# A change to a kernel

A Trainium2 kernel in raw Bass. Each change is traced through the code before it is run; then its result is given, and at the end why.

## The inputs

The reference program's inputs, by name, type and shape:

~~~text
x: float32 [3125, 64]
src: int32 [100000]
dst: int32 [100000]
edge_attr_2: float32 [100000, 2]
L0_gnn_W1: float32 [64, 64]
L0_gnn_a_src1: float32 [64]
L0_gnn_a_dst1: float32 [64]
L0_gnn_b1: float32 [64]
L0_gnn_W2: float32 [64, 64]
L0_gnn_a_src2: float32 [64]
L0_gnn_a_dst2: float32 [64]
L0_gnn_b2: float32 [64]
L1_gnn_W_fc: float32 [64, 64]
L1_gnn_W_attn: float32 [1, 386]
L1_gnn_W_edge: float32 [2, 2]
L1_gnn_W_e2n: float32 [64, 2]
L1_gnn_W_m1: float32 [64, 64]
L1_gnn_W_m2: float32 [64, 64]
L2_gnn_Wk: float32 [2, 64, 64]
L2_gnn_bk: float32 [2, 64]
L2_gnn_Wq: float32 [2, 64, 64]
L2_gnn_bq: float32 [2, 64]
L2_gnn_Wv: float32 [2, 64, 64]
L2_gnn_bv: float32 [2, 64]
L2_gnn_Ws: float32 [2, 64, 64]
L2_gnn_bs: float32 [2, 64]
L2_gnn_bias: float32 [2, 64]
L2_gnn_gamma: float32 [2, 64]
L2_gnn_beta: float32 [2, 64]
L3_gnn_W1: float32 [64, 128]
L3_gnn_b1: float32 [64]
L3_gnn_W2: float32 [64, 64]
L3_gnn_b2: float32 [64]
~~~

## The kernel

This version passes the check below. Parts that the changes do not touch are left out, as marked.

~~~python
import concourse.bass as bass
from concourse import mybir
from contextlib import ExitStack
f32 = mybir.dt.float32
i32 = mybir.dt.int32
u32 = mybir.dt.uint32
bf16 = mybir.dt.bfloat16
ALU = mybir.AluOpType
ACT = mybir.ActivationFunctionType
AX = mybir.AxisListType
P = 128
N, E, D = 3125, 100000, 64
TILES = -(-N // P)
LASTN = N - (TILES - 1) * P
CHUNKS = -(-E // P)
LASTE = E - (CHUNKS - 1) * P
Q = 4
SPANS = -(-CHUNKS // Q)
U = 4
NG = -(-(SPANS + TILES - 1) // U) * U
KEPT = NG // 2
VB = -(-NG * Q // P)
VP = VB * P
REC = 6 * P
NF = 11
F_SRC, F_DREL, F_EREL, F_A0, F_A1, F_M, F_XW, F_SHI, F_W, F_SLO, F_S = range(NF)
WT = D + 1
WA = WT + 3
TW = [WT, WT, WT, 2 * D, 2 * D, D]
BIG = 1e30
LN_EPS = 1e-5
BN_EPS = 1e-5
class At:
    def __init__(self, c, i=None):
        self.c, self.i = c, i
    def times(self, m, a=0):
        return self.c * m + a if self.i is None else self.i * (m * U) + (self.c * m + a)
    def rounds(self, m, a=0):
        return (self.c // U) * m + a if self.i is None else self.i * m + ((self.c // U) * m + a)
    @property
    def slot(self):
        return self.c % U
    def par(self, n):
        return self.c % n
def steps(e, stages, count=NG):
    top = max(lag for lag, _ in stages)
    first = -(-(top + U) // U) * U
    def one(c, i=None):
        for lag, fn in stages:
            if i is not None or 0 <= c - lag < count:
                fn(At(c - lag, i))
    for s in range(first):
        one(s)
    rounds = (count - first) // U
    with e.Fori(0, rounds) as i:
        for k in range(U):
            one(first + k, i)
    for s in range(first + rounds * U, count + top):
        one(s)
def build(nc, A, out):
    ctx = ExitStack()
    with ctx, nc.allow_non_contiguous_dma(reason="small columns and transposed weights"):
        def sb(name, shape, dt=f32):
            return ctx.enter_context(nc.sbuf_tensor(name, shape, dt))
        def pb(name, shape, dt=f32):
            return ctx.enter_context(nc.psum_tensor(name, shape, dt))
        made = {}
        def sem(name):
            if name not in made:
                made[name] = ctx.enter_context(nc.semaphore(name))
            return made[name]
        class Own:
            def __init__(self, e, name):
                self.e, self.sem, self.n = e, sem(name), 0
            def done(self, ins):
                self.n += 1
                ins.then_inc(self.sem, 1)
            def wait(self):
                if self.n:
                    self.e.wait_ge(self.sem, self.n)
            def __call__(self, ins):
                self.done(ins)
                self.wait()
        def gate(e, who, s, val):
            if isinstance(val, int):
                if val > 0:
                    e.wait_ge(s, val)
            else:
                e.wait_ge(s, val)
                e.sem_inc(sem("passed_" + who), 1)
        def hold(e, s, val):
            if not isinstance(val, int) or val > 0:
                e.wait_ge(s, val)
        rec_d = nc.dram_tensor("rec_d", [CHUNKS + 1, REC], i32)
        rows_d = nc.dram_tensor("rows_d", [3, VP * P], bf16)
        tv_d = nc.dram_tensor("tv_d", [VB, P], i32)
        kept_d = nc.dram_tensor("kept_d", [KEPT, P, Q * WT], f32)
        tabs = [nc.dram_tensor(f"tab{k}_d", [TILES * P, w], f32) for k, w in enumerate(TW)]
        X = sb("X", [P, TILES, D])
        X1 = sb("X1", [P, TILES, D])
        TB = sb("TB", [P, TILES, 128])
        KF = sb("KF", [P, TILES, D])
        KS = sb("KS", [P, TILES, 3, D], bf16)
        ROOT = sb("ROOT", [P, TILES, D])
        ACC = sb("ACC", [P, TILES, WA])
        T1 = sb("T1", [P, TILES, D])
        T2 = sb("T2", [P, TILES, D])
        NV = sb("NV", [P, 8, TILES])
        XT = sb("XT", [D + 1, TILES * P])
        WAUG = [sb(f"WAUG{k}", [D + 1, w]) for k, w in enumerate([WT + 2] * 3 + [4 * D] * 2 + [2 * D])]
        WIN = sb("WIN", [D, 8, D])
        WTT = sb("WTT", [D, 6, D])
        W2T = sb("W2T", [D, D])
        AV = sb("AV", [D, 10])
        WE = sb("WE", [2, 2 + 1 + D])
        WES = sb("WES", [P, 2 + 2 * D])
        BIASR = sb("BIASR", [D + 1, 2, D])
        ROW = sb("ROW", [P, 7, D])
        UV = sb("UV", [P, 4, D])
        MU = sb("MU", [P, 2, D])
        MK = sb("MK", [P, 4, D])
        MK2 = sb("MK2", [P, 4, D])
        MK3 = sb("MK3", [P, 4, D])
        CONST = sb("CONST", [P, 1])
        BN = sb("BN", [P, 4, D])
        ident = sb("ident", [P, P])
        ones = sb("ones", [P, P])
        lastones = sb("lastones", [P, P])
        iotab = sb("iotab", [P, P], bf16)
        iotaf = sb("iotaf", [P, P])
        iopf = sb("iopf", [P, 1])
        FLD = sb("FLD", [P, NF, VP])
        TVR = sb("TVR", [1, VP], i32)
        AS = sb("AS", [P, TILES])
        ATB = sb("ATB", [P, 3, TILES], bf16)
        zeros = sb("zeros", [P, P])
        RSTV = sb("RSTV", [P, VB, P])
        ENDV = sb("ENDV", [P, VB, P])
        PM = sb("PM", [P, VB, P])
        SMK = sb("SMK", [P, VB, P])
        HASR = sb("HASR", [1, VP])
        HASE = sb("HASE", [1, VP])
        CINS = sb("CINS", [P, 2, VB])
        CNT = sb("CNT", [P, 2, TILES])
        prep = ExitStack()
        def tmp(name, shape, dt=f32):
            return prep.enter_context(nc.sbuf_tensor(name, shape, dt))
# ... lines 148 to 150 left out
        DST_I = flat(ROOT)[0:125, 0:E // 125].bitcast(i32)
        DST_F = flat(T1)[0:125, 0:E // 125]
        DST_J = flat(T2)[0:125, 0:E // 125]
        START = tmp("START", [P, 32])
        VT_F = tmp("VT_F", [P, 32])
        VT_I = tmp("VT_I", [P, 32], i32)
        VIO_I = tmp("VIO_I", [P, VB], i32)
        VIO = tmp("VIO", [P, VB])
        CMP = tmp("CMP", [P, VB, TILES - 1])
        TVP = tmp("TVP", [P, VB])
        TVPI = tmp("TVPI", [P, VB], i32)
        CVF = tmp("CVF", [P, VB])
        CVI = tmp("CVI", [P, VB], u32)
        RB = tmp("RB", [P, 3, VB, P], bf16)
        PADR = tmp("PADR", [1, REC + 1], i32)
        REC_S = flat(FLD)[:, 0:VB * REC].bitcast(i32).rearrange("p (v r) -> p v r", r=REC)
        VF = tmp("VF", [P, NF - 1, VB, P])
        prep.close()
        IDX = sb("IDX", [P, U, Q], u32)
        G = sb("G", [P, U, Q, 128])
        ROWB = sb("ROWB", [P, U, 2 * Q * P], bf16)
        OT = sb("OT", [P, 2, 2 * Q * P], bf16)
        OHC = sb("OHC", [P, 4, Q * P], bf16)
        OHN = OHC[:, 0:2, :].rearrange("p a (q i) -> p a q i", q=Q)
        RSTB = OHC[0:D, :, :]
        HIS = sb("HIS", [P, Q, TILES], bf16)
        THOT = sb("THOT", [P, 2, Q, TILES], bf16)
        PRD = sb("PRD", [P, Q, TILES])
        OEF = sb("OEF", [P, 2, Q * P])
        OEB = OEF[:, :, :].rearrange("p a w -> p (a w)")[:, 0:Q * P].bitcast(bf16).rearrange("p (a w) -> p a w", a=2)
        SO = sb("SO", [D, 2, Q * P])
        PR = sb("PR", [P, 2, Q, D])
        SG = sb("SG", [P, 2, Q, D])
        MSG = sb("MSG", [P, 2, Q, D])
        XR = [MSG[:, k, :, :].rearrange("p q d -> p (q d)") for k in range(2)]
        HT = sb("HT", [D, 2, Q * P])
        B = [pb(f"bank{k}", [P, 512]) for k in range(8)]
        block = ctx.enter_context(nc.Block())
        AP_ATT = ["L0a", "L0b", "L1"]
        x_t = A["x"]
        def tiled(ap):
            return ap.rearrange("(t p) w -> p t w", p=P)
        KINDS = ["A", "A", "A", "B", "B", "C"]
        NA_BEFORE = [0, 1, 2, 3, 3, 3]
        ROUNDS = NG // U
        def grp(n, g, per=1, a=0):
            return g.times(per, n * NG * per + per + a * per)
        def ring(n, g, per):
            return g.rounds(per, n * ROUNDS * per + per)
        GATP = [None, None, None, 0, 1, None]
        PREP = [None, None, None, 0, 1, 2]
        def rows_free(n, g, a):
            return {"A": ("picked", grp(n, g, a=a)), "B": ("msg_ready", grp(GATP[n] or 0, g, a=a)),
                    "C": ("pre_ready", grp(2, g, a=a))}[KINDS[n]]
        def direct(n, g):
            return KINDS[n] != "A" or g.c % 2 == 0
        def rows_in(n, g):
            if not direct(n, g):
                return f"kept_in{g.slot}", ring(n, g, 16)
            return f"rows_in{g.slot}", ring(n - 3 * (g.c % 2), g, 64)
        def idx_ready(n, g):
            return f"idx_ready{g.slot}", ring(n - 3 * (g.c % 2), g, 1)
        FILLS = [-(-(KEPT - s) // U) for s in range(U)]
        def ahead(n, g, per, a=0):
            return g.rounds(per, n * FILLS[g.slot] * per + per + a * per)
        def kept_all(e, n):
            for s in range(U):
                e.wait_ge(sem(f"kept_out{s}"), 16 * (n + 1) * FILLS[s])
# ... lines 219 to 221 left out
            def fetch(g, done):
                for q in range(Q):
                    e.indirect_dma_start(
                        out=G[:, g.slot, q, 0:w], out_offset=None, in_=tabs[n][:, :],
                        in_offset=bass.IndirectOffsetOnAxis(ap=IDX[:, g.slot, q:q + 1], axis=0),
                    ).then_inc(sem(done), 16)
            def fetch_ahead(g):
                gate(e, "pool", sem("ahead_idx_ready"), g.times(1, n * KEPT + 1))
                gate(e, "pool", sem(f"kept_out{g.slot}"), ahead(n, g, 16, a=-1))
                fetch(g, f"ahead_in{g.slot}")
            def gather(g):
                if direct(n, g):
                    ready, val = idx_ready(n, g)
                    gate(e, "pool", sem(ready), val)
                    fetch(g, f"rows_in{g.slot}")
# ... lines 237 to 240 left out
        def act_ahead(e, n):
            def indices(g):
                gate(e, "act", sem(f"ahead_in{g.slot}"), ahead(n, g, 64, a=-1))
                e.activation(IDX[:, g.slot, :], FLD[:, F_SRC, bass.ds(g.times(2 * Q, Q), Q)], ACT.Copy)\
                    .then_inc(sem("ahead_idx_ready"), 1)
            def keep(g):
                gate(e, "act", sem(f"ahead_in{g.slot}"), ahead(n, g, 64))
                e.dma_start(kept_d[bass.ds(g.times(1), 1), :, :].rearrange("o p (q w) -> p (o q) w", q=Q),
                            G[:, g.slot, :, 0:WT]).then_inc(sem(f"kept_out{g.slot}"), 16)
            steps(e, [(3, keep), (0, indices)], KEPT)
            for s in range(U):
                e.wait_ge(sem(f"ahead_in{s}"), 64 * (n + 1) * FILLS[s])
        def sp_kept(e, n):
            kept_all(e, n)
            def load(g):
                if not direct(n, g):
                    gate(e, "sp", sem("picked"), grp(n, g, a=-U))
                    e.dma_start(G[:, g.slot, :, 0:WT],
                                kept_d[bass.ds(half(g), 1), :, :].rearrange("o p (q w) -> p (o q) w", q=Q))\
                        .then_inc(sem(f"kept_in{g.slot}"), 16)
            steps(e, [(0, load)])
        def sp_stream(e, n):
            w = 2 if KINDS[n] == "A" else 1
            def load(g):
                gate(e, "sp", sem("ohT_ready"), grp(n, g, a=-U))
                at = bass.ds(g.times(Q * P), Q * P)
                e.dma_start(ROWB[:, g.slot, 0:w * Q * P].rearrange("p (r i) -> p r i", r=w),
                            rows_d[0:w, at].unsqueeze(0).to_broadcast([P, w, Q * P])).then_inc(sem(f"row_in{g.slot}"), 16)
                if KINDS[n] == "C":
                    gate(e, "sp", sem("scanned"), grp(0, g, a=-U))
                    e.dma_start(RSTB[:, g.slot, :].unsqueeze(1),
                                rows_d[2:3, at].unsqueeze(0).to_broadcast([D, 1, Q * P])).then_inc(sem(f"reset_in{g.slot}"), 16)
            steps(e, [(0, load)])
        def dve_hot(e, n):
            w = 2 * Q * P if KINDS[n] == "A" else Q * P
            used = ("scores_on_pe", n) if KINDS[n] == "A" else ("spread_on_pe", PREP[n])
            def hot(g):
                gate(e, "dve", sem(used[0]), grp(used[1], g, a=-2))
                hold(e, sem(f"row_in{g.slot}"), ring(n, g, 16))
                e.tensor_scalar(OT[:, g.par(2), 0:w], ROWB[:, g.slot, 0:w], iopf[:, :], None, ALU.is_equal)\
                    .then_inc(sem("ohT_ready"), 1)
            return hot
        def half(g):
            return g.c // 2 if g.i is None else g.i * (U // 2) + g.c // 2
        def tile_of(e, g):
            return e.value_load(TVR[0:1, bass.ds(g.times(Q), 1)], min_val=0, max_val=TILES - 1)
        def pe_scores(e, n):
            e.wait_ge(sem("parts_ready"), n + 1)
            def fn(g):
                bank = B[g.par(2)]
                t = tile_of(e, g)
                gate(e, "pe", sem("ohT_ready"), grp(n, g))
                gate(e, "pe", sem("score_read"), grp(n, g, a=-2))
                for q in range(Q):
                    cand = bank[:, TILES * q:TILES * (q + 1)]
                    for k in range(3):
                        e.matmul(cand, OT[:, g.par(2), (Q + q) * P:(Q + q + 1) * P], ATB[:, k, :], start=(k == 0), stop=False)
                    for k in range(3):
                        mm = e.matmul(cand, OT[:, g.par(2), q * P:(q + 1) * P],
                                      KS[:, bass.ds(t, 1), k, 0:1].rearrange("p a o -> p (a o)").to_broadcast([P, TILES]),
                                      start=False, stop=(k == 2))
                mm.then_inc(sem("scores_on_pe"), 1)
            def count(g):
                gate(e, "pe", sem("counts_hot"), grp(n, g))
                first, last = g.i is None and g.c == 0, g.i is None and g.c == NG - 1
                for q in range(Q):
                    mm = e.matmul(B[2][:, 0:TILES], OHN[:, g.par(2), q, :], THOT[:, g.par(2), q, :],
                                  start=(first and q == 0), stop=(last and q == Q - 1))
                mm.then_inc(sem("counted"), 1)
            steps(e, [(0, fn), (2, count)] if n < 2 else [(0, fn)])
        def dve_scores(e, v, n):
# ... lines 312 to 314 left out
            def hot_counts(g):
                place, tile = [(F_SLO, F_SHI), (F_DREL, F_M)][n]
                vs = bass.ds(g.times(Q), Q)
                gate(e, "dve", sem("counted"), grp(n, g, a=-2))
                e.tensor_tensor(OHN[:, g.par(2), :, :], FLD[:, place, vs].unsqueeze(2).to_broadcast([P, Q, P]),
                                iotaf[:, :].unsqueeze(1).to_broadcast([P, Q, P]), ALU.is_equal)
                e.tensor_tensor(THOT[:, g.par(2), :, :], FLD[:, tile, vs].unsqueeze(2).to_broadcast([P, Q, TILES]),
                                iotaf[:, 0:TILES].unsqueeze(1).to_broadcast([P, Q, TILES]), ALU.is_equal)\
                    .then_inc(sem("counts_hot"), 1)
            def own_tile(g):
                vs = bass.ds(g.times(Q), Q)
                e.tensor_tensor(HIS[:, :, :], FLD[:, F_SHI, vs].unsqueeze(2).to_broadcast([P, Q, TILES]),
                                iotaf[:, 0:TILES].unsqueeze(1).to_broadcast([P, Q, TILES]), ALU.is_equal).then_inc(sem("tile_hot"), 1)
                gate(e, "dve", sem("scores_on_pe"), grp(n, g))
                hold(e, sem("tile_hot"), grp(n, g))
                e.tensor_tensor(PRD[:, :, :], B[g.par(2)][:, 0:TILES * Q].rearrange("p (q t) -> p q t", q=Q),
                                HIS[:, :, :], ALU.mult).then_inc(sem("score_read"), 1)
                hold(e, sem("score_read"), grp(n, g))
                e.tensor_reduce(FLD[:, F_S, vs], PRD[:, :, :], AX.X, ALU.add)
# ... lines 334 to 339 left out
        SV = ROOT[:, :, :].rearrange("p t d -> p (t d)")[:, 0:VP].rearrange("p (k i) -> p k i", k=VB)
        FV = T1[:, :, :].rearrange("p t d -> p (t d)")[:, 0:VP].rearrange("p (k i) -> p k i", k=VB)
        MV = T2[:, :, :].rearrange("p t d -> p (t d)")[:, 0:VP].rearrange("p (k i) -> p k i", k=VB)
        LASTR = XT[0:1, 0:VP]
        CARRY = XT[0:1, VP:2 * VP + 1]
        HALVES = [(0, 4), (4, VB)]
        def turn_blocks(e, src, b0, name):
            for h, (k0, k1) in enumerate(HALVES):
                for k in range(k0, k1):
                    mm = e.transpose(B[b0 + h][:, (k - k0) * P:(k - k0 + 1) * P], src(k), ident[:, :])
            mm.then_inc(sem(name), 1)
        def row_out(e, src, name):
            for h, (k0, k1) in enumerate(HALVES):
                for k in range(k0, k1):
                    mm = e.transpose(B[4 + h][0:1, (k - k0) * P:(k - k0 + 1) * P], src(k), ident[:, :])
            mm.then_inc(sem(name), 1)
        def row_in(e, src, name):
            for k in range(VB):
                mm = e.transpose(B[6][:, k:k + 1], src(k), ident[0:1, 0:1])
            mm.then_inc(sem(name), 1)
# ... lines 360 to 374 left out
        def act_segments(e, n):
# ... lines 376 to 384 left out
            e.wait_ge(sem("weights_back"), n + 1)
            for h, (k0, k1) in enumerate(HALVES):
                mm = e.activation(FLD[:, F_W, k0 * P:k1 * P], B[2 + h][:, 0:(k1 - k0) * P], ACT.Copy)
            mm.then_inc(sem("attention_ready"), 1)
        def dve_segments(e, v, n):
            slope = [0.2, 0.2, 0.01][n]
            s = FLD[:, F_S, :]
            v(e.tensor_tensor(s, s, FLD[:, F_XW, :], ALU.add))
            v(e.scalar_tensor_tensor(out=s, in0=s, scalar=slope, in1=s, op0=ALU.mult, op1=ALU.max))
            e.sem_inc(sem("scores_ready"), 1)
            e.wait_ge(sem("scores_in_rows"), n + 1)
            for k in range(VB):
                sc = e.tensor_tensor_scan(FV[:, k, :], RSTV[:, k, :], SV[:, k, :], -BIG, ALU.add, ALU.max)
            sc.then_inc(sem("prefix_done"), 1)
            e.wait_ge(sem("prefix_row"), n + 1)
            e.memset(CARRY[:, 0:1], -BIG)
            e.tensor_copy(LASTR[:, 0:4 * P], B[4][0:1, :])
            v(e.tensor_copy(LASTR[:, 4 * P:VP], B[5][0:1, 0:VP - 4 * P]))
            e.tensor_tensor_scan(CARRY[:, 1:VP + 1], HASR[:, :], LASTR, -BIG, ALU.add, ALU.max).then_inc(sem("prefix_carry"), 1)
            e.wait_ge(sem("prefix_cols"), n + 1)
            v(e.tensor_copy(CINS[:, 0, :], B[6][:, 0:VB]))
            v(e.tensor_tensor(MV, PM[:, :, :], CINS[:, 0, :].unsqueeze(2).to_broadcast([P, VB, P]), ALU.add))
            v(e.tensor_tensor(FV, MV, FV, ALU.max))
            for k in range(VB):
                sc = e.tensor_tensor_scan(MV[:, k, ::-1], ENDV[:, k, ::-1], FV[:, k, ::-1], -BIG, ALU.add, ALU.max)
            sc.then_inc(sem("suffix_done"), 1)
            e.wait_ge(sem("suffix_row"), n + 1)
            e.memset(CARRY[:, VP:VP + 1], -BIG)
            e.tensor_copy(LASTR[:, 0:4 * P], B[4][0:1, :])
            v(e.tensor_copy(LASTR[:, 4 * P:VP], B[5][0:1, 0:VP - 4 * P]))
            e.tensor_tensor_scan(XT[0:1, 2 * VP - 1:VP - 1:-1], HASE[:, ::-1], XT[0:1, VP - 1::-1], -BIG, ALU.add, ALU.max)\
                .then_inc(sem("suffix_carry"), 1)
            e.wait_ge(sem("suffix_cols"), n + 1)
            v(e.tensor_copy(CINS[:, 1, :], B[6][:, 0:VB]))
            v(e.tensor_tensor(FV, SMK[:, :, :], CINS[:, 1, :].unsqueeze(2).to_broadcast([P, VB, P]), ALU.add))
            v(e.tensor_tensor(MV, MV, FV, ALU.max))
            e.sem_inc(sem("maxima_done"), 1)
            v(e.tensor_tensor(FV, SV, MV, ALU.subtract))
            e.sem_inc(sem("exponents_done"), 1)
            e.wait_ge(sem("attention_ready"), n + 1)
        MLP = [B[1], B[7]]
        def XP(p, k):
            o = Q * P + (k % 2) * Q * D
            return ROWB[:, p + 2 * (k // 2), o:o + Q * D]
        def pe_spread(e, n, bank):
            def fn(g):
                t = tile_of(e, g)
                gate(e, "pe", sem("ohT_ready"), grp(n, g))
                gate(e, "pe", sem("pre_ready"), grp(PREP[n], g, a=-1))
                for q in range(Q):
                    for k in range(3):
                        mm = e.matmul(bank[:, q * D:(q + 1) * D], OT[:, g.par(2), q * P:(q + 1) * P],
                                      KS[:, bass.ds(t, 1), k, :].rearrange("p a w -> p (a w)"),
                                      start=(k == 0), stop=(k == 2))
                mm.then_inc(sem("spread_on_pe"), 1)
            return fn
        def pe_pick(e, n, w, src, ready):
            def fn(g):
                gate(e, "pe", sem(ready[0]), grp(ready[1], g))
                gate(e, "pe", sem("ohF_ready"), grp(n, g))
                gate(e, "pe", sem("sums_added"), grp(n, g, a=-2))
                for q in range(Q):
                    mm = e.matmul(B[5 + g.par(2)][:, 0:w], OEF[:, g.par(2), q * P:(q + 1) * P], src(g, q),
                                  start=(q == 0), stop=(q == Q - 1))
                mm.then_inc(sem("picked"), 1)
            return fn
        def pe_pass(e, n):
# ... lines 452 to 459 left out
            else:
                def turn(g):
                    gate(e, "pe", sem("hidden_ready"), grp(0, g))
                    gate(e, "pe", sem("hT_copied"), grp(0, g, a=-2))
                    for q in range(Q):
                        mm = e.transpose(B[2 + g.par(2)][0:D, q * P:(q + 1) * P], SG[:, g.par(2), q, :], ident[:, :])
                    mm.then_inc(sem("hT_on_pe"), 1)
                def mlp(g):
                    gate(e, "pe", sem("hT_copied"), grp(0, g))
                    gate(e, "pe", sem("scanned"), grp(0, g, a=-2))
                    e.matmul(MLP[g.par(2)][0:D, :], W2T[:, :], HT[:, g.par(2), :], start=True, stop=True).then_inc(sem("mlp_on_pe"), 1)
                def back(g):
                    gate(e, "pe", sem("scanned"), grp(0, g))
                    gate(e, "pe", sem("rest_made"), grp(0, g, a=-1))
                    for q in range(Q):
                        mm = e.transpose(B[4][:, q * D:(q + 1) * D], SO[:, g.par(2), q * P:(q + 1) * P], ident[0:D, 0:D])
                    mm.then_inc(sem("back_on_pe"), 1)
                def pick(g):
                    gate(e, "pe", sem("ends_split"), grp(0, g))
                    gate(e, "pe", sem("sums_added"), grp(n, g, a=-2))
                    for q in range(Q):
                        for k in range(3):
                            mm = e.matmul(B[5 + g.par(2)][:, 0:D], OEB[:, g.par(2), q * P:(q + 1) * P],
                                          XP(g.par(2), k)[:, q * D:(q + 1) * D],
                                          start=(q == 0 and k == 0), stop=(q == Q - 1 and k == 2))
                    mm.then_inc(sem("picked"), 1)
                steps(e, [(3, mlp), (7, pick), (2, turn), (5, back), (0, pe_spread(e, n, B[0]))])
        def act_indices(e, n):
            def fn(g):
                if direct(n, g):
                    free, val = rows_free(n, g, -U)
                    gate(e, "act", sem(free), val)
                    e.activation(IDX[:, g.slot, :], FLD[:, F_SRC, bass.ds(g.times(Q), Q)], ACT.Copy)\
                        .then_inc(sem(idx_ready(n, g)[0]), 1)
            return fn
        def act_pass(e, n):
            kind = KINDS[n]
            if kind == "A":
                def join(g):
                    ready, val = rows_in(n, g)
                    gate(e, "act", sem(ready), val)
                    e.activation(G[:, g.slot, :, WT:WA],
                                 FLD[:, F_A0:F_M + 1, bass.ds(g.times(Q), Q)].rearrange("p f v -> p v f"), ACT.Copy)\
                        .then_inc(sem("rows_whole"), 1)
                steps(e, [(3, join), (0, act_indices(e, n))])
            elif kind == "B":
                def gates(g):
                    gate(e, "act", sem("pre_ready"), grp(PREP[n], g))
                    gate(e, "act", sem("msg_ready"), grp(GATP[n], g, a=-2))
                    e.activation(SG[:, g.par(2), :, :], PR[:, g.par(2), :, :], ACT.Sigmoid).then_inc(sem("gate_ready"), 1)
                steps(e, [(0, act_indices(e, n)), (3, gates)])
            else:
                def hidden(g):
                    gate(e, "act", sem("pre_ready"), grp(2, g))
                    gate(e, "act", sem("hT_on_pe"), grp(0, g, a=-2))
                    e.activation(SG[:, g.par(2), :, :], PR[:, g.par(2), :, :], ACT.Relu).then_inc(sem("hidden_ready"), 1)
                def hT(g):
                    gate(e, "act", sem("hT_on_pe"), grp(0, g))
                    gate(e, "act", sem("mlp_on_pe"), grp(0, g, a=-2))
                    e.activation(HT[:, g.par(2), :], B[2 + g.par(2)][0:D, :], ACT.Copy).then_inc(sem("hT_copied"), 1)
                def ends(g):
                    gate(e, "act", sem("back_on_pe"), grp(0, g))
                    gate(e, "act", sem("picked"), grp(n, g, a=-2))
                    e.activation(XP(g.par(2), 0), B[4][:, 0:Q * D], ACT.Copy).then_inc(sem("ends_copied"), 1)
                steps(e, [(0, act_indices(e, n)), (4, hidden), (5, hT), (8, ends)])
        def dve_add(e, n, w):
            def fn(g):
                t = tile_of(e, g)
                gate(e, "dve", sem("picked"), grp(n, g))
                hold(e, sem("sums_added"), grp(n, g, a=-1))
                e.tensor_tensor(ACC[:, bass.ds(t, 1), 0:w], ACC[:, bass.ds(t, 1), 0:w],
                                B[5 + g.par(2)][:, 0:w].unsqueeze(1), ALU.add).then_inc(sem("sums_added"), 1)
            return fn
        def one_hots(e, g, field, weight=None, out=OEF):
            for q in range(Q):
                vq = bass.ds(g.times(Q, q), 1)
                oh = e.tensor_scalar(out[:, g.par(2), q * P:(q + 1) * P], iotab[:, :], FLD[:, field, vq],
                                     None if weight is None else FLD[:, weight, vq], ALU.is_equal,
                                     *([] if weight is None else [ALU.mult]))
            oh.then_inc(sem("ohF_ready"), 1)
        def dve_pass(e, n):
            kind = KINDS[n]
            if kind == "A":
                def weigh(g):
                    gate(e, "dve", sem("picked"), grp(n, g, a=-2))
                    one_hots(e, g, F_DREL, F_W)
                steps(e, [(0, weigh), (1, dve_add(e, n, WA))])
                return
            def pre(g):
                ready, val = rows_in(n, g)
                gate(e, "dve", sem(ready), val)
                if kind == "B":
                    gate(e, "dve", sem("gate_ready"), grp(GATP[n], g, a=-2))
                else:
                    gate(e, "dve", sem("hidden_ready"), grp(0, g, a=-2))
                hold(e, sem("spread_on_pe"), grp(PREP[n], g))
                e.tensor_tensor(PR[:, g.par(2), :, :], B[0][:, 0:Q * D].rearrange("p (q d) -> p q d", q=Q),
                                G[:, g.slot, :, 0:D], ALU.add).then_inc(sem("pre_ready"), 1)
            if kind == "B":
                def msg(g):
                    gate(e, "dve", sem("picked"), grp(n, g, a=-2))
                    one_hots(e, g, F_DREL)
                    hold(e, sem("gate_ready"), grp(GATP[n], g))
                    e.tensor_tensor(MSG[:, g.par(2), :, :], SG[:, g.par(2), :, :], G[:, g.slot, :, D:2 * D],
                                    ALU.mult).then_inc(sem("msg_ready"), 1)
                steps(e, [(0, dve_hot(e, n)), (2, msg), (1, pre), (3, dve_add(e, n, D))])
            else:
                def scan(g):
                    p, o = g.par(2), 1 - g.par(2)
                    gate(e, "dve", sem(f"reset_in{g.slot}"), ring(0, g, 16))
                    gate(e, "dve", sem("mlp_on_pe"), grp(0, g))
                    gate(e, "dve", sem("back_on_pe"), grp(0, g, a=-2))
                    if g.i is None and g.c == 0:
                        init = -BIG
                    else:
                        init = SO[:, o, Q * P - 1:Q * P]
                        hold(e, sem("scanned"), grp(0, g, a=-1))
                    e.tensor_tensor_scan(SO[:, p, :], RSTB[:, g.slot, :], MLP[g.par(2)][0:D, :], init, ALU.add, ALU.max)\
                        .then_inc(sem("scanned"), 1)
                def split(g):
                    p = g.par(2)
                    gate(e, "dve", sem("picked"), grp(n, g, a=-2))
                    one_hots(e, g, F_EREL, out=OEB)
                    hold(e, sem("ends_copied"), grp(0, g))
                    e.tensor_tensor(XR[p], B[4][:, 0:Q * D], XP(p, 0), ALU.subtract).then_inc(sem("rest_made"), 1)
                    gate(e, "dve", sem("rest_made"), grp(0, g))
                    e.tensor_copy(XP(p, 1), XR[p]).then_inc(sem("second_made"), 1)
                    hold(e, sem("second_made"), grp(0, g))
                    e.tensor_tensor(XP(p, 2), XR[p], XP(p, 1), ALU.subtract).then_inc(sem("ends_split"), 1)
                steps(e, [(6, split), (1, pre), (0, dve_hot(e, n)), (4, scan), (8, dve_add(e, n, D))])
        FULL = CHUNKS - 1
# ... lines 591 to 599 left out
            def load(o, i):
                e.dma_start(o, i).then_inc(w_in, 16)
                n[0] += 16
# ... lines 603 to 625 left out
        WEIGHT_LOADS = 5 + 2 + 4 + 6 + 3 + 2 * 9 + 1 + 7
# ... lines 627 to 630 left out
            def put(o, i):
                e.dma_start(o, i).then_inc(done, 16)
                n[0] += 16
# ... lines 634 to 661 left out
        RECORD_PUTS = 20
        def pool_prep(e):
# ... lines 664 to 672 left out
            for k in range(VB):
                e.indirect_dma_start(out=REC_S[:, k, :], out_offset=None, in_=rec_d[:, :],
                                     in_offset=bass.IndirectOffsetOnAxis(ap=CVI[:, k:k + 1], axis=0)).then_inc(sem("records_in"), 16)
        def dve_prep(e, v):
            v(e.memset(X[:, TILES - 1, :], 0.0))
# ... lines 678 to 724 left out
            HII = REC_S[:, :, 2 * P:3 * P]
# ... lines 726 to 756 left out
            for fl in FIELDS:
                for b0 in range(0, VB, 4):
                    e.wait_ge(sem("fields_on_pe"), r + 1)
                    w = min(4, VB - b0) * P
                    e.tensor_copy(FLD[:, fl, b0 * P:b0 * P + w], B[r % 2][:, 0:w]).then_inc(sem("fields_copied"), 1)
                    r += 1
            for k, row in enumerate([HASR, HASE]):
# ... lines 764 to 783 left out
        FIELDS = [F_SRC, F_DREL, F_EREL, F_A0, F_A1, F_SHI, F_SLO]
        def pe_prep(e):
            e.wait_ge(sem("starts_counted"), 1)
            e.matmul(B[0][:, 0:32], ones[0:125, :], START[0:125, :], start=True, stop=True).then_inc(sem("starts_summed"), 1)
            e.wait_ge(sem("fields_done"), 1)
            r = 0
# ... lines 790 to 816 left out
        WIDE = [WT + 2] * 3 + [4 * D] * 2 + [2 * D]
        PER = [512 // w for w in WIDE]
        PROJ = [-(-TILES // k) for k in PER]
        PBASE = [sum(PROJ[:k]) for k in range(7)]
        TURNS = -(-TILES // 4)
        XIN = [X, X1, X, X, X1, X]
# ... lines 823 to 841 left out
        def act_project(e, n):
            for k in range(TURNS):
                e.wait_ge(sem("xT_on_pe"), n * TURNS + k + 1)
                w = (min(4 * k + 4, TILES) - 4 * k) * P
                e.activation(XT[0:D, k * 4 * P:k * 4 * P + w], B[k % 2][0:D, 0:w], ACT.Copy).then_inc(sem("xT_copied"), 1)
        def dve_project(e, v, n):
            for k in range(PROJ[n]):
# ... lines 849 to 851 left out
                if KINDS[n] == "A":
                    e.tensor_copy(TB[:, t0:t1, 0:WT], bank[:, :, 0:WT])
                    e.tensor_copy(AS[:, t0:t1], bank[:, :, WT])
                    e.tensor_copy(KF[:, t0:t1, 0:1], bank[:, :, WT + 1:WT + 2]).then_inc(sem("proj_copied"), 1)
                elif KINDS[n] == "B":
                    e.tensor_copy(TB[:, t0:t1, :], bank[:, :, 0:2 * D])
                    e.tensor_copy(KF[:, t0:t1, :], bank[:, :, 2 * D:3 * D])
                    e.tensor_copy(ROOT[:, t0:t1, :], bank[:, :, 3 * D:4 * D]).then_inc(sem("proj_copied"), 1)
                else:
                    e.tensor_copy(TB[:, t0:t1, 0:D], bank[:, :, 0:D])
                    e.tensor_copy(KF[:, t0:t1, :], bank[:, :, D:2 * D]).then_inc(sem("proj_copied"), 1)
            e.wait_ge(sem("proj_copied"), PBASE[n + 1])
            if n == 2:
# ... lines 865 to 881 left out
            if n == 2:
                e.tensor_scalar(FLD[:, F_XW, :], FLD[:, F_A0, :], WES[:, 0:1], None, ALU.mult).then_inc(sem("edge_term"), 1)
                e.wait_ge(sem("edge_term"), 1)
                e.scalar_tensor_tensor(out=FLD[:, F_XW, :], in0=FLD[:, F_A1, :], scalar=WES[:, 1:2], in1=FLD[:, F_XW, :],
# ... lines 886 to 888 left out
        def sp_table(e, n):
            w = TW[n]
            e.wait_ge(sem("proj_copied"), PBASE[n + 1])
            e.dma_start(tiled(tabs[n][:, :]), TB[:, :, 0:w]).then_inc(sem("table_written"), 16)
            e.wait_ge(sem("table_written"), 16 * (n + 1))
        def sums_pe(e, src, bank, o, masked):
            for t in range(TILES):
                lhs = lastones if masked and t == TILES - 1 else ones
                mm = e.matmul(bank[:, o:o + D], lhs[:, :], src[:, t, :], start=(t == 0), stop=(t == TILES - 1))
            mm.then_inc(sem("summed"), 1)
        def per_node(ap):
            return ap.unsqueeze(2).to_broadcast([P, TILES, D])
        def per_feat(ap):
            return ap.unsqueeze(1).to_broadcast([P, TILES, D])
        Z = TB[:, :, 0:D]
        def pe_moments(e):
            for s in range(2):
                e.wait_ge(sem("weighted_z"), s + 1)
                sums_pe(e, T1, B[4], s * D, False)
            for s in range(2):
                e.wait_ge(sem("powers_z"), s + 1)
                sums_pe(e, T2, B[5], (2 * s) * D, False)
                sums_pe(e, T1, B[5], (2 * s + 1) * D, False)
        def moments(e, v):
            for s in range(2):
                v(e.tensor_tensor(T1[:, :, :], Z, per_node(CNT[:, s, :]), ALU.mult))
                e.sem_inc(sem("weighted_z"), 1)
                e.wait_ge(sem("summed"), s + 1)
            v(e.tensor_scalar(MU[:, :, :].rearrange("p s d -> p (s d)"), B[4][:, 0:2 * D], 1.0 / E, None, ALU.mult))
            for s in range(2):
                v(e.tensor_tensor(T1[:, :, :], Z, per_feat(MU[:, s, :]), ALU.subtract))
                v(e.tensor_tensor(T2[:, :, :], T1[:, :, :], T1[:, :, :], ALU.mult))
                v(e.tensor_tensor(T2[:, :, :], T2[:, :, :], per_node(CNT[:, s, :]), ALU.mult))
                v(e.tensor_tensor(T1[:, :, :], T1[:, :, :], T2[:, :, :], ALU.mult))
                e.sem_inc(sem("powers_z"), 1)
                e.wait_ge(sem("summed"), 2 + 2 * s + 2)
            mk = MK[:, :, :].rearrange("p s d -> p (s d)")
            a = MK2[:, :, :].rearrange("p s d -> p (s d)")
            b = MK3[:, :, :].rearrange("p s d -> p (s d)")
            v(e.tensor_scalar(mk, B[5][:, 0:4 * D], 1.0 / E, None, ALU.mult))
            v(e.tensor_scalar(a, mk, -1.0, None, ALU.mult))
            v(e.tensor_tensor(a, a, mk, ALU.max))
            v(e.tensor_scalar(a, a, 1e-18, None, ALU.max))
            e.sem_inc(sem("moments_in"), 1)
            v(e.tensor_scalar(b, mk, 0.0, None, ALU.is_gt))
            v(e.tensor_scalar(mk, mk, 0.0, None, ALU.is_lt))
            v(e.tensor_tensor(b, b, mk, ALU.subtract))
            e.wait_ge(sem("roots_done"), 1)
            v(e.tensor_tensor(b, b, a, ALU.mult))
            v(e.tensor_tensor(b, b, UV[:, :, :].rearrange("p s d -> p (s d)"), ALU.mult))
            v(e.tensor_reduce(CONST[:, :], b, AX.X, ALU.add))
            v(e.tensor_scalar(KF[:, :, 0], KF[:, :, 0], CONST[:, :], None, ALU.add))
        def act_moments(e):
            e.wait_ge(sem("moments_in"), 1)
            a = MK2[:, :, :].rearrange("p (s k) d -> p s k d", k=2)
            e.activation(a[:, :, 0, :], a[:, :, 0, :], ACT.Sqrt)
            e.activation(a[:, :, 1, :], a[:, :, 1, :], ACT.Ln).then_inc(sem("log_done"), 1)
            e.wait_ge(sem("log_done"), 1)
            e.activation(a[:, :, 1, :], a[:, :, 1, :], ACT.Exp, scale=1.0 / 3).then_inc(sem("roots_done"), 1)
        def layernorm(e, v, last_n):
            v(e.tensor_tensor(T1[:, :, :], T1[:, :, :], X[:, :, :], ALU.add))
            v(e.tensor_reduce(NV[:, 0, :], T1[:, :, :], AX.X, ALU.add))
            v(e.tensor_scalar(NV[:, 0, :], NV[:, 0, :], 1.0 / D, None, ALU.mult))
            v(e.tensor_tensor(T1[:, :, :], T1[:, :, :], per_node(NV[:, 0, :]), ALU.subtract))
            v(e.tensor_tensor(T2[:, :, :], T1[:, :, :], T1[:, :, :], ALU.mult))
            v(e.tensor_reduce(NV[:, 1, :], T2[:, :, :], AX.X, ALU.add))
            v(e.tensor_scalar(NV[:, 1, :], NV[:, 1, :], 1.0 / D, LN_EPS, ALU.mult, ALU.add))
            e.sem_inc(sem("ln_var"), 1)
            e.wait_ge(sem("ln_root"), last_n + 1)
            v(e.reciprocal(NV[:, 3, :], NV[:, 2, :]))
            v(e.tensor_tensor(X[:, :, :], T1[:, :, :], per_node(NV[:, 3, :]), ALU.mult))
        def act_layernorm(e, k):
            e.wait_ge(sem("ln_var"), k + 1)
            e.activation(NV[:, 2, :], NV[:, 1, :], ACT.Sqrt).then_inc(sem("ln_root"), 1)
        def dve_finish(e, v, n):
# ... lines 964 to 1003 left out
            elif n < 5:
                l = n - 3
                v(e.tensor_tensor(T1[:, :, :], ACC[:, :, 0:D], ROOT[:, :, :], ALU.add))
                v(e.tensor_scalar(T1[:, :, :], T1[:, :, :], 0.0, None, ALU.max))
                e.sem_inc(sem("bn_in"), 1)
                e.wait_ge(sem("summed"), 6 + 2 * l + 1)
                v(e.tensor_scalar(BN[:, 0, :], B[4][:, 0:D], 1.0 / N, None, ALU.mult))
                v(e.tensor_tensor(T1[:, :, :], T1[:, :, :], per_feat(BN[:, 0, :]), ALU.subtract))
                v(e.tensor_tensor(T2[:, :, :], T1[:, :, :], T1[:, :, :], ALU.mult))
                e.sem_inc(sem("bn_sq"), 1)
                e.wait_ge(sem("summed"), 6 + 2 * l + 2)
                v(e.tensor_scalar(BN[:, 1, :], B[5][:, 0:D], 1.0 / N, BN_EPS, ALU.mult, ALU.add))
                e.sem_inc(sem("bn_var"), 1)
                e.wait_ge(sem("bn_root"), l + 1)
                v(e.reciprocal(BN[:, 3, :], BN[:, 2, :]))
# ... lines 1019 to 1030 left out
        def pe_finish(e, n):
            if n in (3, 4):
                e.wait_ge(sem("bn_in"), n - 2)
                sums_pe(e, T1, B[4], 0, True)
                e.wait_ge(sem("bn_sq"), n - 2)
                sums_pe(e, T2, B[5], 0, True)
        def act_finish(e, n):
            if n < 2:
                e.wait_ge(sem("self_in"), n + 1)
                e.activation(NV[:, 6, :], NV[:, 4, :], ACT.Exp)
                e.activation(NV[:, 7, :], NV[:, 5, :], ACT.Exp).then_inc(sem("self_out"), 1)
            if n in (3, 4):
                e.wait_ge(sem("bn_var"), n - 2)
                e.activation(BN[:, 2, :], BN[:, 1, :], ACT.Sqrt).then_inc(sem("bn_root"), 1)
            if n in (1, 2, 4, 5):
                act_layernorm(e, {1: 0, 2: 1, 4: 2, 5: 3}[n])
        @block.gpsimd
        def _(e):
            pool_prep(e)
            for n in range(6):
                pool_pass(e, n)
# ... lines 1052 to 1071 left out
        def _(e):
            pe_prep(e)
            e.wait_ge(sem("walk_in"), 16)
            for n in range(6):
                pe_project(e, n)
                if n == 2:
                    pe_moments(e)
                if KINDS[n] == "A":
                    pe_scores(e, n)
                    pe_segments(e, n)
                pe_pass(e, n)
                pe_finish(e, n)
        @block.scalar
        def _(e):
            act_prep(e)
            for n in range(6):
                act_project(e, n)
                if n == 2:
                    act_moments(e)
                if KINDS[n] == "A":
                    act_ahead(e, n)
                    act_segments(e, n)
                act_pass(e, n)
                act_finish(e, n)
# ... lines 1096 to 1109 left out
_INS = ["x", "src", "dst", "edge_attr_2", "L0_gnn_W1", "L0_gnn_a_src1", "L0_gnn_a_dst1", "L0_gnn_b1", "L0_gnn_W2",
# ... lines 1111 to 1114 left out
def kernel(**inputs):
# ... lines 1116 to 1121 left out
    for name in _INS:
        a = _np.ascontiguousarray(inputs[name])
        arrays[f"in_{name}"] = a
        args[name] = nc.dram_tensor(f"in_{name}", a.shape, _mybir.dt.from_np(a.dtype), kind="ExternalInput").ap()
    result = nc.dram_tensor("out_0", (N, D), _mybir.dt.float32, kind="ExternalOutput").ap()
# ... lines 1127 to 1130 left out
~~~

## The check

Each version is built for the chip and then run in the instruction-level simulator with its race detector on. The run must end, and the outputs must be finite and agree with the reference within bounds. A version can fail by a data race, a semaphore race, a deadlock, NaN or inf, wrong values, a read of memory that it has not written, or a refusal by the build. The simulator fills memory that was never written with NaN and refuses most reads of bytes that still belong to an earlier tile. The race detector takes semaphore waits and drains, with what follows from them, as order. Queue order serves between TensorE's matmuls and transposes, except in the row-tile case below; on another engine it does not order a compute instruction's write after an earlier compute instruction's read, whatever the distance. It also counts as data races, when nothing orders them, two engines on one PSUM bank and 32-partition quadrant, reads included; two matmuls from different row tiles of one tiling mode into one bank and quadrant; and two Pool instructions in which different Q7 cores both read or both write the same 16 partitions, the cores being counted from each operand's start partition. A wait on an engine's compute instruction covers its earlier compute instructions. Most reads of SBUF or PSUM bytes last written under another tensor's name are refused, padding included.

## Change 1, to the kernel above

~~~diff
--- before.py
+++ after.py
@@ -11,6 +11,7 @@
 P = 128
 N, E, D = 3125, 100000, 64
 TILES = -(-N // P)
+assert TILES % 8 == 1
 LASTN = N - (TILES - 1) * P
 CHUNKS = -(-E // P)
 LASTE = E - (CHUNKS - 1) * P
@@ -176,6 +177,7 @@
         HIS = sb("HIS", [P, Q, TILES], bf16)
         THOT = sb("THOT", [P, 2, Q, TILES], bf16)
         PRD = sb("PRD", [P, Q, TILES])
+        GF = sb("GF", [P, 2, 2, Q])
         OEF = sb("OEF", [P, 2, Q * P])
         OEB = OEF[:, :, :].rearrange("p a w -> p (a w)")[:, 0:Q * P].bitcast(bf16).rearrange("p (a w) -> p a w", a=2)
         SO = sb("SO", [D, 2, Q * P])
@@ -250,6 +252,8 @@
             steps(e, [(3, keep), (0, indices)], KEPT)
             for s in range(U):
                 e.wait_ge(sem(f"ahead_in{s}"), 64 * (n + 1) * FILLS[s])
+            for c in range(U):
+                indices_of(e, n, At(c))
         def sp_kept(e, n):
             kept_all(e, n)
             def load(g):
@@ -386,6 +390,7 @@
             for h, (k0, k1) in enumerate(HALVES):
                 mm = e.activation(FLD[:, F_W, k0 * P:k1 * P], B[2 + h][:, 0:(k1 - k0) * P], ACT.Copy)
             mm.then_inc(sem("attention_ready"), 1)
+            e.wait_ge(sem("attention_ready"), n + 1)
         def dve_segments(e, v, n):
             slope = [0.2, 0.2, 0.01][n]
             s = FLD[:, F_S, :]
@@ -484,16 +489,27 @@
                                           start=(q == 0 and k == 0), stop=(q == Q - 1 and k == 2))
                     mm.then_inc(sem("picked"), 1)
                 steps(e, [(3, mlp), (7, pick), (2, turn), (5, back), (0, pe_spread(e, n, B[0]))])
+        def indices_of(e, n, g):
+            if direct(n, g):
+                free, val = rows_free(n, g, -U)
+                gate(e, "act", sem(free), val)
+                e.activation(IDX[:, g.slot, :], FLD[:, F_SRC, bass.ds(g.times(Q), Q)], ACT.Copy)\
+                    .then_inc(sem(idx_ready(n, g)[0]), 1)
         def act_indices(e, n):
             def fn(g):
-                if direct(n, g):
-                    free, val = rows_free(n, g, -U)
-                    gate(e, "act", sem(free), val)
-                    e.activation(IDX[:, g.slot, :], FLD[:, F_SRC, bass.ds(g.times(Q), Q)], ACT.Copy)\
-                        .then_inc(sem(idx_ready(n, g)[0]), 1)
+                if KINDS[n] != "A" or g.i is not None or g.c >= U:
+                    indices_of(e, n, g)
             return fn
+        COPIED = [0, 1, 2, None, None, 3]
         def act_pass(e, n):
             kind = KINDS[n]
+            def fields(g):
+                gate(e, "act", sem("ohF_ready"), grp(n, g, a=-2))
+                at = bass.ds(g.times(Q), Q)
+                if kind == "A":
+                    e.activation(GF[:, g.par(2), :, :], FLD[:, F_DREL:F_W + 1:F_W - F_DREL, at], ACT.Copy).then_inc(sem("group_fields"), 1)
+                else:
+                    e.activation(GF[:, g.par(2), 0, :], FLD[:, F_EREL, at], ACT.Copy).then_inc(sem("group_fields"), 1)
             if kind == "A":
                 def join(g):
                     ready, val = rows_in(n, g)
@@ -501,7 +517,7 @@
                     e.activation(G[:, g.slot, :, WT:WA],
                                  FLD[:, F_A0:F_M + 1, bass.ds(g.times(Q), Q)].rearrange("p f v -> p v f"), ACT.Copy)\
                         .then_inc(sem("rows_whole"), 1)
-                steps(e, [(3, join), (0, act_indices(e, n))])
+                steps(e, [(3, join), (1, fields), (0, act_indices(e, n))])
             elif kind == "B":
                 def gates(g):
                     gate(e, "act", sem("pre_ready"), grp(PREP[n], g))
@@ -521,7 +537,7 @@
                     gate(e, "act", sem("back_on_pe"), grp(0, g))
                     gate(e, "act", sem("picked"), grp(n, g, a=-2))
                     e.activation(XP(g.par(2), 0), B[4][:, 0:Q * D], ACT.Copy).then_inc(sem("ends_copied"), 1)
-                steps(e, [(0, act_indices(e, n)), (4, hidden), (5, hT), (8, ends)])
+                steps(e, [(0, act_indices(e, n)), (4, hidden), (5, hT), (8, fields), (8, ends)])
         def dve_add(e, n, w):
             def fn(g):
                 t = tile_of(e, g)
@@ -530,19 +546,19 @@
                 e.tensor_tensor(ACC[:, bass.ds(t, 1), 0:w], ACC[:, bass.ds(t, 1), 0:w],
                                 B[5 + g.par(2)][:, 0:w].unsqueeze(1), ALU.add).then_inc(sem("sums_added"), 1)
             return fn
-        def one_hots(e, g, field, weight=None, out=OEF):
+        def one_hots(e, g, at, out=OEF, weighted=False):
             for q in range(Q):
-                vq = bass.ds(g.times(Q, q), 1)
-                oh = e.tensor_scalar(out[:, g.par(2), q * P:(q + 1) * P], iotab[:, :], FLD[:, field, vq],
-                                     None if weight is None else FLD[:, weight, vq], ALU.is_equal,
-                                     *([] if weight is None else [ALU.mult]))
+                oh = e.tensor_scalar(out[:, g.par(2), q * P:(q + 1) * P], iotab[:, :], at(q),
+                                     GF[:, g.par(2), 1, q:q + 1] if weighted else None, ALU.is_equal,
+                                     *([ALU.mult] if weighted else []))
             oh.then_inc(sem("ohF_ready"), 1)
         def dve_pass(e, n):
             kind = KINDS[n]
             if kind == "A":
                 def weigh(g):
                     gate(e, "dve", sem("picked"), grp(n, g, a=-2))
-                    one_hots(e, g, F_DREL, F_W)
+                    gate(e, "dve", sem("group_fields"), grp(COPIED[n], g))
+                    one_hots(e, g, lambda q: GF[:, g.par(2), 0, q:q + 1], weighted=True)
                 steps(e, [(0, weigh), (1, dve_add(e, n, WA))])
                 return
             def pre(g):
@@ -558,7 +574,7 @@
             if kind == "B":
                 def msg(g):
                     gate(e, "dve", sem("picked"), grp(n, g, a=-2))
-                    one_hots(e, g, F_DREL)
+                    one_hots(e, g, lambda q: FLD[:, F_DREL, bass.ds(g.times(Q, q), 1)])
                     hold(e, sem("gate_ready"), grp(GATP[n], g))
                     e.tensor_tensor(MSG[:, g.par(2), :, :], SG[:, g.par(2), :, :], G[:, g.slot, :, D:2 * D],
                                     ALU.mult).then_inc(sem("msg_ready"), 1)
@@ -579,7 +595,8 @@
                 def split(g):
                     p = g.par(2)
                     gate(e, "dve", sem("picked"), grp(n, g, a=-2))
-                    one_hots(e, g, F_EREL, out=OEB)
+                    gate(e, "dve", sem("group_fields"), grp(COPIED[n], g))
+                    one_hots(e, g, lambda q: GF[:, g.par(2), 0, q:q + 1], out=OEB)
                     hold(e, sem("ends_copied"), grp(0, g))
                     e.tensor_tensor(XR[p], B[4][:, 0:Q * D], XP(p, 0), ALU.subtract).then_inc(sem("rest_made"), 1)
                     gate(e, "dve", sem("rest_made"), grp(0, g))
@@ -891,11 +908,13 @@
             e.wait_ge(sem("proj_copied"), PBASE[n + 1])
             e.dma_start(tiled(tabs[n][:, :]), TB[:, :, 0:w]).then_inc(sem("table_written"), 16)
             e.wait_ge(sem("table_written"), 16 * (n + 1))
-        def sums_pe(e, src, bank, o, masked):
-            for t in range(TILES):
-                lhs = lastones if masked and t == TILES - 1 else ones
-                mm = e.matmul(bank[:, o:o + D], lhs[:, :], src[:, t, :], start=(t == 0), stop=(t == TILES - 1))
-            mm.then_inc(sem("summed"), 1)
+        def side_by_side(bank):
+            return bank[:, :].rearrange("p (t d) -> p d t", d=D)
+        def sums_pe(e, src, bank, masked):
+            for t in range(0, TILES - 1, 8):
+                e.matmul(bank[:, :], ones[:, :], src[:, t:t + 8, :].rearrange("p t d -> p (t d)"), start=(t == 0), stop=False)
+            e.matmul(bank[:, 0:D], (lastones if masked else ones)[:, :], src[:, TILES - 1, :], start=False, stop=True)\
+                .then_inc(sem("summed"), 1)
         def per_node(ap):
             return ap.unsqueeze(2).to_broadcast([P, TILES, D])
         def per_feat(ap):
@@ -904,17 +923,19 @@
         def pe_moments(e):
             for s in range(2):
                 e.wait_ge(sem("weighted_z"), s + 1)
-                sums_pe(e, T1, B[4], s * D, False)
+                sums_pe(e, T1, B[s], False)
             for s in range(2):
                 e.wait_ge(sem("powers_z"), s + 1)
-                sums_pe(e, T2, B[5], (2 * s) * D, False)
-                sums_pe(e, T1, B[5], (2 * s + 1) * D, False)
+                sums_pe(e, T2, B[2 + 2 * s], False)
+                sums_pe(e, T1, B[3 + 2 * s], False)
         def moments(e, v):
             for s in range(2):
                 v(e.tensor_tensor(T1[:, :, :], Z, per_node(CNT[:, s, :]), ALU.mult))
                 e.sem_inc(sem("weighted_z"), 1)
                 e.wait_ge(sem("summed"), s + 1)
-            v(e.tensor_scalar(MU[:, :, :].rearrange("p s d -> p (s d)"), B[4][:, 0:2 * D], 1.0 / E, None, ALU.mult))
+                v(e.tensor_reduce(MU[:, s, :], side_by_side(B[s]), AX.X, ALU.add))
+            mu = MU[:, :, :].rearrange("p s d -> p (s d)")
+            v(e.tensor_scalar(mu, mu, 1.0 / E, None, ALU.mult))
             for s in range(2):
                 v(e.tensor_tensor(T1[:, :, :], Z, per_feat(MU[:, s, :]), ALU.subtract))
                 v(e.tensor_tensor(T2[:, :, :], T1[:, :, :], T1[:, :, :], ALU.mult))
@@ -922,10 +943,12 @@
                 v(e.tensor_tensor(T1[:, :, :], T1[:, :, :], T2[:, :, :], ALU.mult))
                 e.sem_inc(sem("powers_z"), 1)
                 e.wait_ge(sem("summed"), 2 + 2 * s + 2)
+                for k in range(2):
+                    v(e.tensor_reduce(MK[:, 2 * s + k, :], side_by_side(B[2 + 2 * s + k]), AX.X, ALU.add))
             mk = MK[:, :, :].rearrange("p s d -> p (s d)")
             a = MK2[:, :, :].rearrange("p s d -> p (s d)")
             b = MK3[:, :, :].rearrange("p s d -> p (s d)")
-            v(e.tensor_scalar(mk, B[5][:, 0:4 * D], 1.0 / E, None, ALU.mult))
+            v(e.tensor_scalar(mk, mk, 1.0 / E, None, ALU.mult))
             v(e.tensor_scalar(a, mk, -1.0, None, ALU.mult))
             v(e.tensor_tensor(a, a, mk, ALU.max))
             v(e.tensor_scalar(a, a, 1e-18, None, ALU.max))
@@ -1007,12 +1030,14 @@
                 v(e.tensor_scalar(T1[:, :, :], T1[:, :, :], 0.0, None, ALU.max))
                 e.sem_inc(sem("bn_in"), 1)
                 e.wait_ge(sem("summed"), 6 + 2 * l + 1)
-                v(e.tensor_scalar(BN[:, 0, :], B[4][:, 0:D], 1.0 / N, None, ALU.mult))
+                v(e.tensor_reduce(BN[:, 0, :], side_by_side(B[4]), AX.X, ALU.add))
+                v(e.tensor_scalar(BN[:, 0, :], BN[:, 0, :], 1.0 / N, None, ALU.mult))
                 v(e.tensor_tensor(T1[:, :, :], T1[:, :, :], per_feat(BN[:, 0, :]), ALU.subtract))
                 v(e.tensor_tensor(T2[:, :, :], T1[:, :, :], T1[:, :, :], ALU.mult))
                 e.sem_inc(sem("bn_sq"), 1)
                 e.wait_ge(sem("summed"), 6 + 2 * l + 2)
-                v(e.tensor_scalar(BN[:, 1, :], B[5][:, 0:D], 1.0 / N, BN_EPS, ALU.mult, ALU.add))
+                v(e.tensor_reduce(BN[:, 1, :], side_by_side(B[5]), AX.X, ALU.add))
+                v(e.tensor_scalar(BN[:, 1, :], BN[:, 1, :], 1.0 / N, BN_EPS, ALU.mult, ALU.add))
                 e.sem_inc(sem("bn_var"), 1)
                 e.wait_ge(sem("bn_root"), l + 1)
                 v(e.reciprocal(BN[:, 3, :], BN[:, 2, :]))
@@ -1031,9 +1056,9 @@
         def pe_finish(e, n):
             if n in (3, 4):
                 e.wait_ge(sem("bn_in"), n - 2)
-                sums_pe(e, T1, B[4], 0, True)
+                sums_pe(e, T1, B[4], True)
                 e.wait_ge(sem("bn_sq"), n - 2)
-                sums_pe(e, T2, B[5], 0, True)
+                sums_pe(e, T2, B[5], True)
         def act_finish(e, n):
             if n < 2:
                 e.wait_ge(sem("self_in"), n + 1)
~~~

### Trace

1. The diff in order.
 - `assert TILES % 8 == 1`.
 - New SBUF `GF` [P,2,2,Q].
 - `act_ahead` ends with `indices_of` for c = 0..3 (IDX, `idx_ready*`, and through them G).
 - `act_segments` gains a wait on `attention_ready`.
 - `indices_of` is split out, and `act_indices` skips static c < U for kind A.
 - `COPIED` and `fields` are new (GF, `group_fields`, `ohF_ready`), at lag 1 in A and lag 8 in C.
 - `one_hots` takes its scalar from a callable; `weigh` and `split` gate on `group_fields`.
 - `sums_pe` runs 512 columns at a time over whole banks; moments use B[0]..B[5], batch norm B[4] and B[5]; `tensor_reduce` folds each bank.

2. Constants. TILES = 25 and 25 % 8 = 1, so the assert holds. CHUNKS = 782, SPANS = 196, NG = 220, KEPT = 110, VB = 7, VP = 896. FILLS = 28, 28, 27, 27.

3. Space. GF is 16 floats, 64 bytes. Tensors up to `CNT` sum to 165010 bytes per partition. Those after `prep.close()` sum to IDX 64, G 8192, ROWB 8192, OT 4096, OHC 4096, HIS 200, THOT 400, PRD 400, GF 64, OEF 4096, SO 4096, PR/SG/MSG 6144, HT 4096 = 44136. The total is 209146. The Trainium skill's SBUF page leaves about 208 KiB, so about 3,700 bytes remain before padding once `prep.close()` has freed the temporaries. Space fits.

4. Early indices: which run? In kind A `direct` is true for even c, so c = 0 and 2. For n=0 the gate is `grp(0, g, a=-4)`, -3 and -1, skipped. For n=1 it is 217 and 219; slot 0 was last used by group 216, whose pick makes `picked` 217. Slot 2's last group, 218, makes 219. Both match.

5. Could the write of IDX slots 0 and 2 meet a prefetch DMA that still reads them? Just before stands `e.wait_ge(sem(f"ahead_in{s}"), 64 * (n + 1) * FILLS[s])` for every slot: 1792 for slot 0 at n=0, the total of 28 fills of four DMAs. All prefetches have landed, so the index columns are free.

6. Are indices issued twice or lost? `steps` has top 3, first = 8, so c = 0..7 are static. `if KINDS[n] != "A" or g.i is not None or g.c >= U` drops exactly 0..3. Looped groups have `g.i` set and the tail has c ≥ U. Each `idx_ready{slot}` still gets the same number of increments in group order, so `ring(...)` values stand.

7. Pool may now start gather(0) into G slot 0 before segments. Could it overwrite a slot that `keep`'s DMA still reads? The last keep of slot 0 is group 108, completing `kept_out0`. The Pool lines after `gather`, 237 to 240, are left out. The printed lines give this much: `kept_all(e, n)` takes any engine, and printed `sp_kept` calls it only on SP, whose `load` serves odd groups. Nothing printed in `act_ahead` made ACT wait for `kept_out`, so the old `idx_ready0` carried no such order from there either. Part of `act_segments` is also left out. Printed code neither loses a kept wait nor shows an unordered pair; this remains the open risk.

8. `fields` in A. The slice `F_DREL:F_W + 1:F_W - F_DREL` is 1:9:7, fields 1 and 8, giving [P,2,4] against GF[:, par, :, :] of [P,2,4]. Both are SBUF fp32, which ACT may read and write. F_W is written by ACT itself in `act_segments`; the new `e.wait_ge(sem("attention_ready"), n + 1)` orders that write before the read. F_DREL dates from preparation. Both GF rows are written before any read in a weighted pass.

9. GF reuse. ACT writes half g%2 after `ohF_ready` ≥ n·220 + g − 1, which means the one-hots of g−2 finished. At n=0, g=0 and 1 give -1 and 0, skipped; g=2 needs 1; g=219 needs 218. `ohF_ready` counts once per group in all six passes, so n=5, g=0 needs 1099 of 1100 already made. The increment sits on the last of four instructions, which covers the earlier three. Reads are ordered before the overwrite.

10. `group_fields` is raised in passes 0, 1, 2, 5. COPIED = 0, 1, 2, 3 gives targets 1, 221, 441 and 661 for g=0, matching the counts. Only ACT raises it.

11. Deadlock in A? At ACT step s: join(s−3), fields(s−1), indices(s). fields(s−1) needs weigh(s−3), which needs fields(s−3), issued at step s−2, and picked(s−5), whose join was at s−2. indices(s) needs picked(s−4), whose join was at s−1 and whose fields were at s−3. At s=8: fields(7) needs weigh(5), which needs picked(3); join(3) ran at step 6. The tail follows the same pattern, and every dependence points backwards.

12. Deadlock in C? fields(g) and ends(g) both sit at ACT step g+8, with fields first. fields(g) needs split(g−2)'s one-hots; those need fields(g−2), at step g+6, and picked(g−4). ends(g) already needs picked(g−2), a stronger condition. split(g) already waited for ends(g), so waiting for fields(g) earlier on the same DVE step closes no ring. C reads only GF row 0, the row it writes.

13. `F_W` is overwritten in `act_segments(n+1)`. Is that after ACT's own last `fields` read? DVE waits for group_fields of g=219, its one-hots feed PE, and `weights_back` for n+1 comes only after DVE's later `exponents_done` work. The chain is made of semaphores and does not rest on queue order.

14. `one_hots` operands: [P,1] fp32 scalars, two of one dtype in `weigh`, start partition 0 as for `iotab`. The Vector page's same-dtype condition holds. B keeps its FLD column through the lambda.

15. `sums_pe`. t = 0, 8, 16 write 8·64 = 512 columns, one full bank; the fourth matmul writes columns 0:64 from tile 24 with start=False. The PSUM page says that start clears the bank's bits, and later matmuls add where bits are set: t=0 set all 512, so tiles 8..23 and tile 24 add. Is the missing stop on columns 64:512 a fault? The page says last_mm has no observable effect on hardware, which leaves the simulator open. `lastones` still applies only to tile 24.

16. The fold: `"p (t d) -> p d t"` gives [P,64,8], reduced along X to [P,64], summing tiles ≡ j mod 8 over j, all 25. VectorE reads one PSUM input and writes SBUF fp32, which is legal.

17. Moment banks. B[0], B[1] for s=0,1; `summed` 1, 2. Then T2 goes to B[2], B[4] and T1 to B[3], B[5]; the waits are 4 and 6, matching `2 + 2 * s + 2`. `MK[2s+k]` takes B[2+2s+k], the old column order. MU is reduced for both s before it is scaled and read.

18. Bank conflicts. Does someone still use B[0]..B[3] when moments begin? DVE has waited `proj_copied` PBASE[3] before the later n==2 work; projections consume ACT's B[0]/B[1] turns, though `pe_project`'s waits are left out. ACT's B[2]/B[3] reads of n=1 end in `attention_ready`, awaited by DVE before `weighted_z`. Afterwards each reduce is wrapped in `v`, finished before `parts_ready` can reflect the corrected KF; that increment's line is left out.

19. Batch norm: B[5] was last read by `dve_add`; `bn_in` follows `v(...)` on DVE, whose wait covers earlier reads. Bank granularity is unchanged from 64 to 512 columns, and both reduces finish inside `v`. `summed` still gets one increment per call, so 6+2l+1 and 6+2l+2 hold.

20. Weighing. No printed line yields a fault. The riskiest new access is Pool's earlier gather into G slots 0 and 2; on the IDX side it is closed by the `ahead_in` waits, while the G side rests on unseen Pool lines. The next riskiest, GF reuse, is closed by `gate(e, "act", sem("ohF_ready"), grp(n, g, a=-2))`. The forecast is a pass, with a data race on G as the main alternative.

Verdict before the run: it passes the check (chance of passing: 84 in 100).

### Result

The version passed the check.

## Why change 1 passed

A near version failed with a data race:

~~~text
RaceCondition: Single-core race (core 0)
READ(FLD) without proper synchronization with prior op WRITE(FLD) which is Activation instruction #255, but this READ is only synchronized with Activation instructions through #252.
Prior Instruction I-7636 : ACT Activation wait:S[weights_back]>=1 out=[dt.float32@FLD_set+7168:[[9856, 128], [1, 512]]] in=[dt.float32@bank2_set:[[512, 128], [1, 512]], 0, 1, 0] func=ActivationFunctionType.Copy 
Current Instruction I-7639 : ACT Activation out=[dt.float32@GF_set:[[16, 128], [1, 8]]] in=[dt.float32@FLD_set+896:[[9856, 128], [6272, 2], [1, 4]], 0, 1, 0] func=ActivationFunctionType.Copy  update:S[group_fields]++1
~~~

From that version to this one (the hunks that bear on the fault; 9 others are left out):

~~~diff
--- before.py
+++ after.py
@@ -388,4 +391,5 @@
                 mm = e.activation(FLD[:, F_W, k0 * P:k1 * P], B[2 + h][:, 0:(k1 - k0) * P], ACT.Copy)
             mm.then_inc(sem("attention_ready"), 1)
+            e.wait_ge(sem("attention_ready"), n + 1)
         def dve_segments(e, v, n):
             slope = [0.2, 0.2, 0.01][n]
~~~

The easiest place to break is the new copy in `fields`, where ACT reads `FLD` rows `F_DREL` and `F_W` right after ACT itself wrote `F_W` in `act_segments`. Before the change the printed reader of the weights was DVE, in `one_hots`, behind `e.wait_ge(sem("attention_ready"), n + 1)` at the end of `dve_segments`. Moving the read to ACT leaves that wait on another engine.

The line that keeps it right is the new `e.wait_ge(sem("attention_ready"), n + 1)` after `mm.then_inc(sem("attention_ready"), 1)` in `act_segments`.

The near version lacks it. Its message names I-7636, the ACT copy from `bank2` into `FLD` at element 7168 of each partition (8·896 = 7168, the start of row 8, so `F_W`), and I-7639, the read at element 896 with step 6272 = 7·896, rows 1 and 8, into `GF`. The read was synchronized only through Activation instruction #252, the write is #255.

The deciding rule comes from the check and the message: ACT's queue order does not order a read after its own write. The strict FIFO that the TensorE page gives ScalarE is issue order; the Vector page reports a stale ScalarE accumulator output used as the next `scale`.

On a chip. No chip run of this version is shown, and a pass in the simulator leaves that open.

The trace in hindsight. The forecast was right. Step 8 decided it: it names the ACT write of `F_W`, the ACT read and the wait between them. Step 6 says "drops exactly 0..3", true for kind A. Step 7 rested on left-out lines of the Pool pass and of `act_segments`, and step 18 on left-out lines of `pe_project` and on the left-out line that raises `parts_ready`; the pass settles those doubts for the simulator only.

To carry over. When a read moves to the engine that itself wrote the bytes, check for a semaphore wait on that engine between write and read, because the wait that protected the old reader stands on another engine.
